# Semaphore waits of the general attention path moved from loop heads to loop tails, and the sync engine's fast-path pair loop unrolled

A Trainium2 kernel in raw Bass, reviewed for correctness before it was run.

## The reference

~~~python
import numpy as np
import jax
import jax.numpy as jnp
def _softmax(x, axis=-1):
    return jax.nn.softmax(x, axis=axis)
def _gelu(x):
    return jax.nn.gelu(x, approximate=True)
def _silu(x):
    return jax.nn.silu(x)
def _sigmoid(x):
    return jax.nn.sigmoid(x)
def _layernorm(x, axis=-1, eps=1e-05):
    m = jnp.mean(x, axis=axis, keepdims=True)
    v = jnp.var(x, axis=axis, keepdims=True)
    return (x - m) / jnp.sqrt(v + eps)
def _scatter_add(tgt, idx, src, axis=0):
    return tgt.at[idx].add(src)
def _segment_sum(src, seg, n):
    return jax.ops.segment_sum(src, seg, n)
kernel_name = 'mk_cond_seq_d1_seqx_r4_a2fa7e'
def setup_inputs(seed: int=0):
    np.random.seed(seed)
    _w = jnp.asarray
    def _rec_inputs():
        import jax
        import jax.numpy as jnp
        _rk = jax.random.key(seed)
        x = -0.0002928 + 1 * jax.random.normal(jax.random.fold_in(_rk, 1), (2, 1024, 256), jnp.float32)
        _lenS = 1024 - jax.random.randint(jax.random.fold_in(_rk, 7), (2,), 0, max(1, 1024 // 4) + 1, jnp.int32)
        _lenS2 = 1024 - jax.random.randint(jax.random.fold_in(_rk, 8), (2,), 0, max(1, 1024 // 4) + 1, jnp.int32)
        cond_1024 = 0.0061147 + 1.02565 * jax.random.normal(jax.random.fold_in(_rk, 11), (2, 256), jnp.float32)
        _validS = jnp.arange(1024)[None, :] < _lenS[:, None]
        _validS2 = jnp.arange(1024)[None, :] < _lenS2[:, None]
        _causal = jnp.tril(jnp.ones((1024, 1024), dtype=bool))
        mask_BxS_bk0 = jnp.logical_not(jnp.broadcast_to(_validS[:, :], (2, 1024)))
        return (x, cond_1024, mask_BxS_bk0)
    x, cond_1024, mask_BxS_bk0 = _rec_inputs()
    def _L0_cond_setup():
        import jax, jax.numpy as jnp
        import numpy as np
        B, N, C = (4, 256, 256)
        H = 16
        D = C // H
        FF = 4 * C
        EPS = 1e-05
        def _layernorm(x):
            mu = jnp.mean(x, axis=-1, keepdims=True)
            var = jnp.mean(jnp.square(x - mu), axis=-1, keepdims=True)
            return (x - mu) * jax.lax.rsqrt(var + EPS)
        def _modulate(x, shift, scale):
            return x * (1.0 + scale[:, None, :]) + shift[:, None, :]
        def _attention(x, node_mask, qkv_w, proj_w, proj_b):
            b, n, c = x.shape
            qkv = (x @ qkv_w).reshape(b, n, 3, H, D)
            q, k, v = jnp.moveaxis(qkv, 2, 0)
            q = q.transpose(0, 2, 1, 3)
            k = k.transpose(0, 2, 1, 3)
            v = v.transpose(0, 2, 1, 3)
            scale = D ** (-0.5)
            scores = jnp.einsum('bhnd,bhmd->bhnm', q, k) * scale
            mask = node_mask[:, None, None, :]
            scores = jnp.where(mask, scores, -jnp.inf)
            attn = jax.nn.softmax(scores, axis=-1)
            out = jnp.einsum('bhnm,bhmd->bhnd', attn, v)
            out = out.transpose(0, 2, 1, 3).reshape(b, n, c)
            return out @ proj_w + proj_b
        def _mlp(x, fc1_w, fc1_b, fc2_w, fc2_b):
            h = jax.nn.gelu(x @ fc1_w + fc1_b, approximate=False)
            return h @ fc2_w + fc2_b
        key = jax.random.key(seed)
        ks = jax.random.split(key, 16)
        s = 0.02
        return {'x': jax.random.normal(ks[0], (B, N, C), jnp.float32), 'c': jax.random.normal(ks[1], (B, C), jnp.float32), 'node_mask': jax.random.randint(ks[2], (B, N), 0, 2) > 0, 'qkv_w': jax.random.normal(ks[3], (C, 3 * C), jnp.float32) * s, 'proj_w': jax.random.normal(ks[4], (C, C), jnp.float32) * s, 'proj_b': jnp.zeros((C,), jnp.float32), 'fc1_w': jax.random.normal(ks[5], (C, FF), jnp.float32) * s, 'fc1_b': jnp.zeros((FF,), jnp.float32), 'fc2_w': jax.random.normal(ks[6], (FF, C), jnp.float32) * s, 'fc2_b': jnp.zeros((C,), jnp.float32), 'ada1_w': jax.random.normal(ks[7], (C, C), jnp.float32) * s, 'ada1_b': jnp.zeros((C,), jnp.float32), 'ada2_w': jax.random.normal(ks[8], (C, 6 * C), jnp.float32) * s, 'ada2_b': jnp.zeros((6 * C,), jnp.float32)}
    _L0_cond_all = _L0_cond_setup()
    _L0_cond_in = {k: v for k, v in _L0_cond_all.items() if k in ('qkv_w', 'proj_w', 'proj_b', 'fc1_w', 'fc1_b', 'fc2_w', 'fc2_b', 'ada1_w', 'ada1_b', 'ada2_w', 'ada2_b')}
    del _L0_cond_all
    return {'x': x, 'cond_1024': cond_1024, 'mask_BxS_bk0': mask_BxS_bk0, 'L0_cond_qkv_w': _L0_cond_in['qkv_w'], 'L0_cond_proj_w': _L0_cond_in['proj_w'], 'L0_cond_proj_b': _L0_cond_in['proj_b'], 'L0_cond_fc1_w': _L0_cond_in['fc1_w'], 'L0_cond_fc1_b': _L0_cond_in['fc1_b'], 'L0_cond_fc2_w': _L0_cond_in['fc2_w'], 'L0_cond_fc2_b': _L0_cond_in['fc2_b'], 'L0_cond_ada1_w': _L0_cond_in['ada1_w'], 'L0_cond_ada1_b': _L0_cond_in['ada1_b'], 'L0_cond_ada2_w': _L0_cond_in['ada2_w'], 'L0_cond_ada2_b': _L0_cond_in['ada2_b']}
def reference(x, cond_1024, mask_BxS_bk0, L0_cond_qkv_w, L0_cond_proj_w, L0_cond_proj_b, L0_cond_fc1_w, L0_cond_fc1_b, L0_cond_fc2_w, L0_cond_fc2_b, L0_cond_ada1_w, L0_cond_ada1_b, L0_cond_ada2_w, L0_cond_ada2_b):
    import jax
    import jax.numpy as jnp
    def _L0_cond_ref(x, c, node_mask, qkv_w, proj_w, proj_b, fc1_w, fc1_b, fc2_w, fc2_b, ada1_w, ada1_b, ada2_w, ada2_b):
        import jax, jax.numpy as jnp
        import numpy as np
        B, N, C = (4, 256, 256)
        H = 16
        D = C // H
        FF = 4 * C
        EPS = 1e-05
        def _layernorm(x):
            mu = jnp.mean(x, axis=-1, keepdims=True)
            var = jnp.mean(jnp.square(x - mu), axis=-1, keepdims=True)
            return (x - mu) * jax.lax.rsqrt(var + EPS)
        def _modulate(x, shift, scale):
            return x * (1.0 + scale[:, None, :]) + shift[:, None, :]
        def _attention(x, node_mask, qkv_w, proj_w, proj_b):
            b, n, c = x.shape
            qkv = (x @ qkv_w).reshape(b, n, 3, H, D)
            q, k, v = jnp.moveaxis(qkv, 2, 0)
            q = q.transpose(0, 2, 1, 3)
            k = k.transpose(0, 2, 1, 3)
            v = v.transpose(0, 2, 1, 3)
            scale = D ** (-0.5)
            scores = jnp.einsum('bhnd,bhmd->bhnm', q, k) * scale
            mask = node_mask[:, None, None, :]
            scores = jnp.where(mask, scores, -jnp.inf)
            attn = jax.nn.softmax(scores, axis=-1)
            out = jnp.einsum('bhnm,bhmd->bhnd', attn, v)
            out = out.transpose(0, 2, 1, 3).reshape(b, n, c)
            return out @ proj_w + proj_b
        def _mlp(x, fc1_w, fc1_b, fc2_w, fc2_b):
            h = jax.nn.gelu(x @ fc1_w + fc1_b, approximate=False)
            return h @ fc2_w + fc2_b
        ada = jax.nn.silu(c @ ada1_w + ada1_b) @ ada2_w + ada2_b
        shift_msa, scale_msa, gate_msa, shift_mlp, scale_mlp, gate_mlp = jnp.split(ada, 6, axis=1)
        attn_out = _attention(x, node_mask, qkv_w, proj_w, proj_b)
        x = x + gate_msa[:, None, :] * _modulate(_layernorm(attn_out), shift_msa, scale_msa)
        mlp_out = _mlp(x, fc1_w, fc1_b, fc2_w, fc2_b)
        x = x + gate_mlp[:, None, :] * _modulate(_layernorm(mlp_out), shift_mlp, scale_mlp)
        return x
    x = _L0_cond_ref(x, cond_1024, mask_BxS_bk0, L0_cond_qkv_w, L0_cond_proj_w, L0_cond_proj_b, L0_cond_fc1_w, L0_cond_fc1_b, L0_cond_fc2_w, L0_cond_fc2_b, L0_cond_ada1_w, L0_cond_ada1_b, L0_cond_ada2_w, L0_cond_ada2_b)
    return x
_drawn_inputs = setup_inputs
def setup_inputs(seed=0):
    import zlib
    import numpy as np
    out = dict(_drawn_inputs(seed))
    spreads = {'L0_cond_proj_b': (0.0, 0.1),
     'L0_cond_fc1_b': (0.0, 0.28),
     'L0_cond_fc2_b': (0.0, 0.1),
     'L0_cond_ada1_b': (0.0, 0.319),
     'L0_cond_ada2_b': (0.0, 0.1)}
    factors = {}
    for name, (base, spread) in spreads.items():
        noise = np.random.default_rng([zlib.crc32(name.encode()), seed]).standard_normal(out[name].shape)
        drawn = base * np.exp(spread * noise) if base else spread * noise
        out[name] = jnp.asarray(drawn.astype(out[name].dtype))
    for name, factor in factors.items():
        out[name] = (out[name] * factor).astype(out[name].dtype)
    return out
~~~

## The kernel before

This version passed the check below.

Parts that the change does not touch are left out, as marked.

~~~python
from contextlib import ExitStack
import numpy as np
import concourse.bass as bass
from concourse import mybir
F32 = mybir.dt.float32
BF16 = mybir.dt.bfloat16
I32 = mybir.dt.int32
U8 = mybir.dt.uint8
ALU = mybir.AluOpType
ACT = mybir.ActivationFunctionType
AX = mybir.AxisListType
NB, S, C, H = 2, 1024, 256, 16
D = C // H
FF = 4 * C
EPS = 1e-5
P = 128
KC = C // P
HC = P // D
T = NB * S
BLK = 512
KB = 256
NKB = S // KB
KEYS_FAST = KB
KT = KB // P
UNITS = NB * H // 4
QT = S // P
CHUNKS = 8
ROWS = 100
ONE_ROW, MAX_ROW = 96, 97
MASKED = 1.0e30
Q_PARTS = (0, 1, 2, 0, 1, 0)
K_PARTS = (0, 0, 0, 1, 1, 2)
def cond_block(nc, xT, x, cT, mask, mask_cols, ident, wqkv, wp, bp, w1, b1, w2, b2, wa1, ba1, wa2, ba2, out):
    ot_dram = nc.dram_tensor("attention_rows", (UNITS, P, S), F32, kind="Internal").ap()
    with ExitStack() as ctx:
        def sb(name, shape, dt):
            return ctx.enter_context(nc.sbuf_tensor(name, shape, dt))
        def sem(name):
            return ctx.enter_context(nc.semaphore(name))
# ... lines 40 to 81 left out
        identb = sb("identb", [P, P], BF16)
        mask8 = sb("mask8", [P, NB * QT], U8)
        maskc = sb("maskc", [P, NB, QT], F32)
        maskb = sb("maskb", [P, NB, KT], F32)
        mrow8 = sb("mrow8", [1, NB, S], U8)
# ... lines 87 to 89 left out
        flag = sb("flag", [1, 1], I32)
        nmax = sb("nmax", [P, 2, 4, QT], F32)
        nmsp = sb("nmsp", [P, 2, 3, 4 * QT], BF16)
        nmrest = sb("nmrest", [P, 2, 4 * QT], F32)
        nmT = sb("nmT", [96, 2, P], BF16)
        nmall = sb("nmall", [P, UNITS, 4 * QT], F32)
        PS = ctx.enter_context(nc.psum_tensor("PS", [P, 8, BLK], F32))
        hid = [view(r_qst, 4096 * i, [FF // P, BLK]) for i in range(2)]
# ... lines 98 to 129 left out
        ot_dma, nd_dma = [sem("ot_dma0"), sem("ot_dma1")], sem("nd_dma")
        recip_done, attn_ready = sem("recip_done"), sem("attn_ready")
        flag_step = sem("flag_step")
        sp_passed = sem("sp_passed")
        dve_step = sem("dve_step")
        g_x, g_proj, g_hi, g_mid, g_lo, g_kdma = (sem(n) for n in ("g_x", "g_proj", "g_hi", "g_mid", "g_lo", "g_kdma"))
        g_mx, g_red, g_min = (sem(n) for n in ("g_mx", "g_red", "g_min"))
        g_nm, g_nmT, g_nmTe, g_mdma = (sem(n) for n in ("g_nm", "g_nmT", "g_nmTe", "g_mdma"))
        g_rest, g_vm, g_vcol, g_vu, g_zero, g_zdma, g_old = (sem(n) for n in (
            "g_rest", "g_vm", "g_vcol", "g_vu", "g_zero", "g_zdma", "g_old"))
        g_st, g_exp, g_pv, g_add, g_store = (sem(n) for n in ("g_st", "g_exp", "g_pv", "g_add", "g_store"))
        xb_loaded, out_dma = [sem("xb_loaded0"), sem("xb_loaded1")], [sem("out_dma0"), sem("out_dma1")]
        y1_mm, x1T_mm, fc1_mm, fc2_mm = (sem(n) for n in ("y1_mm", "x1T_mm", "fc1_mm", "fc2_mm"))
# ... lines 143 to 146 left out
        ITEMS = [("q", 0, 0, 0), ("q", 0, 0, 1), ("k", 0), ("k", 1), ("v", 0), ("v", 1), ("q", 0, 1, 0), ("q", 0, 1, 1),
                 ("q", 1, 0, 0), ("q", 1, 0, 1), ("q", 1, 1, 0), ("q", 1, 1, 1)]
        SPLITS = [it for it in ITEMS if it[0] != "v"]
        bank_of = {it: n % 8 for n, it in enumerate(ITEMS)}
        N_Q = len(Q_PARTS) * 16
        G_KDMA = 16 * NB * (KC * len(K_PARTS) + 1)
        def parts_of(item):
            if item[0] == "k":
                return ksp[:, item[1]]
            _, b, c, half = item
            return qsp[:, (2 * b + c) % 2, :, half * BLK:(half + 1) * BLK]
        def slot(u, qt, pair):
            return 2 * QT * u + 2 * qt + pair
        def chunk_of(k):
            return k // 4, k // 2 % 2, k % 2
        block = ctx.enter_context(nc.Block())
        def sp_wait(signal, value):
            nc.sync.wait_ge(signal, value)
            nc.sync.sem_inc(sp_passed, 1)
        def general_sp(sp, xv, k_rows):
            xg = xTs[:, :, 0:NB * KB].rearrange("p k (b t) -> p k b t", b=NB)
            def project(k, kb):
                sp_wait(g_proj, k)
                for b in range(NB):
                    sp.dma_start(xg[:, :, b, :], xv[:, :, b, bass.ds(kb * KB, KB)]).then_inc(g_x, 16)
                sp_wait(g_lo, k + 1)
                for b in range(NB):
                    for c in range(KC):
                        k_rows(b, c, g_kdma)
                    sp.dma_start(kst[ONE_ROW:ONE_ROW + 1, H * b:H * (b + 1), :],
                                 mbias[0:1, b:b + 1, bass.ds(kb * KB, KB)].to_broadcast([1, H, KB])).then_inc(g_kdma, 16)
                sp_wait(g_kdma, G_KDMA * (k + 1))
            with sp.Fori(0, NKB) as kb:
                sp_wait(g_mx, 2 * QT * UNITS * kb)
                project(kb, kb)
            with sp.Fori(0, UNITS) as u:
                sp_wait(g_nmTe, u + 1)
                sp.dma_start(qst[MAX_ROW:ROWS, bass.ds(4 * u, 4), :], nmT[:, 0, :]).then_inc(g_mdma, 16)
                sp_wait(g_mdma, 16 * (u + 1))
            sp.wait_ge(g_zero, 1)
            with sp.Fori(0, UNITS) as u:
                sp.dma_start(ot_dram[bass.ds(u, 1), :, :].rearrange("o p t -> (o p) t"), ots[:, 0, :]).then_inc(g_zdma, 16)
                sp_wait(g_zdma, 16 * (u + 1))
            with sp.Fori(0, NKB) as kb:
                project(kb + NKB, kb)
                with sp.Fori(0, UNITS) as u:
                    row = ot_dram[bass.ds(u, 1), :, :].rearrange("o p t -> (o p) t")
                    sp.dma_start(ots[:, 0, :], row).then_inc(g_old, 16)
                    sp_wait(g_add, 2 * UNITS * kb + 2 * u + 2)
                    sp.dma_start(row, ots[:, 1, :]).then_inc(g_store, 16)
                    sp_wait(g_store, 16 * UNITS * kb + 16 * u + 16)
            with sp.Fori(0, 4) as v:
                rows = ot_dram[bass.ds(2 * v, 2), :, :].rearrange("g (i r) t -> (g i) r t", r=2 * D)
                sp_wait(attn_ready, v)
                sp.dma_start(numer[:, :], rows[:, 0:D, :]).then_inc(nd_dma, 16)
                sp.dma_start(denom[:, :], rows[:, D:2 * D, :]).then_inc(nd_dma, 16)
        def general_pe(pe, scores, scores_T, with_v):
            def project(k, with_values):
                pe.wait_ge(g_x, 32 * k + 32)
                pe.wait_ge(g_rest, k)
                xg = xTs[:, :, 0:NB * KB]
                for c in range(KC):
                    for kc in range(KC):
                        last = nc.tensor.matmul(PS[:, c, :], wqkvs[:, kc, C + P * c:C + P * (c + 1)], xg[:, kc, :],
                                                start=kc == 0, stop=kc == KC - 1)
                if with_values:
                    for b in range(NB):
                        for kt in range(KT):
                            for kc in range(KC):
                                last = nc.tensor.matmul(PS[:, 2 + b, kt * C:(kt + 1) * C],
                                                        xg[:, kc, KB * b + P * kt:KB * b + P * (kt + 1)],
                                                        wqkvs[:, kc, 2 * C:3 * C], start=kc == 0, stop=kc == KC - 1)
                last.then_inc(g_proj, 1)
            pe.wait_ge(q_ready, 4)
            with pe.Fori(0, NKB) as kb:
                project(kb, False)
                with pe.Fori(0, UNITS) as u:
                    n = 2 * QT * UNITS * kb + 2 * QT * u
                    pe.wait_ge(g_kdma, G_KDMA * kb + G_KDMA)
                    pe.wait_ge(g_red, n)
                    for qt in range(QT):
                        for pr in range(2):
                            if qt >= 1:
                                pe.wait_ge(g_red, n + 2 * qt + pr - 1)
                            for i in range(2):
                                last = scores(PS[:, 4 + pr, KB * i:KB * (i + 1)], u, 2 * pr + i, qt)
                            last.then_inc(g_mx, 1)
            with pe.Fori(0, UNITS) as u:
                pe.wait_ge(g_nm, 5 * u + 5)
                nc.tensor.transpose(PS[0:96, 6, 0:P // 2].bitcast(BF16), nmsp[:, 0, :, :].rearrange("p s m -> p (s m)"),
                                    identb[:, :]).then_inc(g_nmT, 1)
            pe.wait_ge(g_mdma, 16 * UNITS)
            with pe.Fori(0, NKB) as kb:
                pe.wait_ge(g_exp, CHUNKS * UNITS * kb)
                project(kb + NKB, True)
                with pe.Fori(0, UNITS) as u:
                    n = CHUNKS * UNITS * kb + CHUNKS * u
                    pe.wait_ge(g_kdma, G_KDMA * (kb + NKB) + G_KDMA)
                    pe.wait_ge(g_vm, kb + 1)
                    pe.wait_ge(g_vu, UNITS * kb + u + 1)
                    for k in range(CHUNKS):
                        scores_T(k % 2, u, k).then_inc(g_st, 1)
                        pe.wait_ge(g_exp, n + k + 1)
                        if k % 4 == 0:
                            pe.wait_ge(g_add, 2 * UNITS * kb + 2 * u + k // 4)
                        with_v(k, 0).then_inc(g_pv, 1)
        def general_dve(dve, split_maxima, reciprocals):
            def parts_of_k(k):
                dve.wait_ge(g_hi, k + 1)
                nc.vector.tensor_tensor(rest[:, :, :], PS[:, 0:2, :], ksp[:, :, 0, :], ALU.subtract).then_inc(g_rest, 1)
                dve.wait_ge(g_rest, k + 1)
                nc.vector.tensor_copy(ksp[:, :, 1, :], rest[:, :, :]).then_inc(g_mid, 1)
                dve.wait_ge(g_mid, k + 1)
                nc.vector.tensor_tensor(ksp[:, :, 2, :], rest[:, :, :], ksp[:, :, 1, :], ALU.subtract).then_inc(g_lo, 1)
            nc.vector.memset(nmall[:, :, :], 3.0e38).then_inc(g_min, 1)
            with dve.Fori(0, NKB) as kb:
                parts_of_k(kb)
                with dve.Fori(0, UNITS) as u:
                    n = 2 * QT * UNITS * kb + 2 * QT * u
                    dve.wait_ge(g_min, UNITS * kb + u + 1)
                    for qt in range(QT):
                        for pr in range(2):
                            dve.wait_ge(g_mx, n + 2 * qt + pr + 1)
                            nc.vector.tensor_reduce(nmax[:, 0, 2 * pr:2 * pr + 2, qt],
                                                    PS[:, 4 + pr, :].rearrange("p (i t) -> p i t", i=2),
                                                    AX.X, ALU.max, negate=True).then_inc(g_red, 1)
                    dve.wait_ge(g_red, n + 2 * QT)
                    old = nmall[:, bass.ds(u, 1), :].rearrange("p o m -> p (o m)")
                    nc.vector.tensor_tensor(old, old, nmax[:, 0, :, :].rearrange("p i t -> p (i t)"), ALU.min).then_inc(g_min, 1)
            dve.wait_ge(g_min, NKB * UNITS + 1)
            with dve.Fori(0, UNITS) as u:
                split_maxima(nmall[:, bass.ds(u, 1), :].rearrange("p o m -> p (o m)"), 0, g_nm, 5 * u)
                dve.wait_ge(g_nmT, u + 1)
                dve.wait_ge(g_mdma, 16 * u)
                nc.vector.tensor_copy(nmT[:, 0, :], PS[0:96, 6, 0:P // 2].bitcast(BF16)).then_inc(g_nmTe, 1)
            nc.vector.memset(ots[:, 0, :], 0.0).then_inc(g_zero, 1)
            with dve.Fori(0, NKB) as kb:
                parts_of_k(kb + NKB)
                nc.vector.tensor_copy(maskb[:, :, :], maskc[:, :, bass.ds(kb * KT, KT)]).then_inc(g_vcol, 1)
                dve.wait_ge(g_vcol, kb + 1)
                for b in range(NB):
                    for kt in range(KT):
                        nc.vector.tensor_scalar(vaug[:, 4 * b:4 * (b + 1), kt, :, 0:D],
                                                PS[:, 2 + b, C * kt:C * (kt + 1)].rearrange("p (g i d) -> p g i d", i=4, d=D),
                                                maskb[:, b, kt:kt + 1], None, ALU.mult)
                        for g in range(4):
                            last = nc.vector.tensor_copy(vaug[:, 4 * b + g, kt, :, D:2 * D],
                                                         maskb[:, b, kt:kt + 1][:, :, None].to_broadcast([P, 4, D]))
                last.then_inc(g_vm, 1)
                with dve.Fori(0, UNITS) as u:
                    for half in range(2):
                        dve.wait_ge(g_pv, CHUNKS * UNITS * kb + CHUNKS * u + 4 * half + 4)
                        if half == 0:
                            dve.wait_ge(g_old, 16 * UNITS * kb + 16 * u + 16)
                        nc.vector.tensor_tensor(ots[:, 1, BLK * half:BLK * (half + 1)], PS[:, 7, :],
                                                ots[:, 0, BLK * half:BLK * (half + 1)], ALU.add).then_inc(g_add, 1)
            with dve.Fori(0, 4) as v:
                reciprocals(v + 1)
        @block.sync
        def _(sp):
# ... lines 307 to 326 left out
            def stack_k(b, c):
                sp.wait_ge(lo_done, SPLITS.index(("k", c)) + 1)
                k_rows(b, c, k_dma)
            stack_q(0, 0)
            stack_k(0, 0)
            stack_k(0, 1)
            stack_k(1, 0)
            stack_k(1, 1)
            sp.wait_ge(rows_dma, 16 * (NB + 1))
            sp.wait_ge(k_dma, NB * KC * 16 * len(K_PARTS))
            sp.wait_ge(q_dma[0], N_Q)
            sp.sem_inc(q_ready, 1)
            for v in range(1, 4):
                stack_q(v // 2, v % 2)
                sp.wait_ge(q_dma[v], N_Q)
                sp.sem_inc(q_ready, 1)
            def load_rows(v):
                rows = ot_dram[bass.ds(2 * v, 2), :, :].rearrange("g (i r) t -> (g i) r t", r=2 * D)
                sp.dma_start(numer[:, :], rows[:, 0:D, :]).then_inc(nd_dma, 16)
                sp.dma_start(denom[:, :], rows[:, D:2 * D, :]).then_inc(nd_dma, 16)
            def pair(v, first=False, last=False):
                for j in range(2):
                    if not (last and j == 1):
                        sp_wait(nmT_evac, 2 * v + j + 2)
                        sp.dma_start(qst[MAX_ROW:ROWS, bass.ds(8 * v + 4 * j + 4, 4), :],
                                     nmT[:, (j + 1) % 2, :]).then_inc(m_dma, 16)
                    if j == 0 and not first:
                        sp_wait(ot_dma[0], 16 * v)
                        sp_wait(ot_dma[1], 16 * v)
                        sp_wait(attn_ready, v - 1)
                        load_rows(v - 1)
                    sp_wait(ot_evac, 4 * v + 2 * j + 2)
                    sp.dma_start(ot_dram[bass.ds(2 * v + j, 1), :, :].rearrange("o p t -> (o p) t"),
                                 ots[:, j, :]).then_inc(ot_dma[j], 16)
            with nc.sync.register("sp_flag") as r:
                sp.wait_ge(consts, 3)
                sp.reg_load(r, flag[0:1, 0:1])
                with sp.If_eq(r, 0):
                    sp.wait_ge(nmT_evac, 1)
                    sp.dma_start(qst[MAX_ROW:ROWS, 0:4, :], nmT[:, 0, :]).then_inc(m_dma, 16)
                    pair(0, first=True)
                    with sp.Fori(1, 3) as v:
                        pair(v)
                    pair(3, last=True)
                    sp.wait_ge(ot_dma[0], 64)
                    sp.wait_ge(ot_dma[1], 64)
                    sp.wait_ge(attn_ready, 3)
                    load_rows(3)
                with sp.If_ne(r, 0):
                    general_sp(sp, xT.rearrange("(k p) (b t) -> p k b t", p=P, b=NB), k_rows)
            xd = x.rearrange("(t p) c -> p t c", p=P)
            od = out.rearrange("(t p) c -> p t c", p=P)
            sp.wait_ge(attn_ready, 4)
            for t in range(2):
                sp.dma_start(xb[t][:, :, :], xd[:, 4 * t:4 * t + 4, :]).then_inc(xb_loaded[t], 16)
            for t in range(4):
                if t < 2:
                    sp.wait_ge(x1_done, t + 1)
                    sp.dma_start(xb[t][:, :, :], xd[:, 4 * t + 8:4 * t + 12, :]).then_inc(xb_loaded[t], 16)
                sp.wait_ge(fin_done, t + 1)
                sp.dma_start(od[:, 4 * t:4 * t + 4, :], fin[t % 2][:, :, :]).then_inc(out_dma[t % 2], 16)
            for s_ in out_dma:
                sp.wait_ge(s_, 32)
        @block.gpsimd
        def _(pool):
            nc.gpsimd.memset(kst[96:ROWS, :, :], 1.0).then_inc(rows_set, 1)
            pool.wait_ge(rows_set, 1)
            pool.wait_ge(consts, 4)
            for u in range(UNITS):
                for kt in range(KT):
                    last = nc.gpsimd.tensor_copy(
                        vaug[:, u, kt, :, D:2 * D],
                        maskc[:, u // 4, QT - KT + kt:QT - KT + kt + 1][:, :, None].to_broadcast([P, 4, D]))
            last.then_inc(vmask_done, 1)
            for n, it in enumerate(SPLITS):
                pool.wait_ge(mid_done, n + 1)
                parts = parts_of(it)
                nc.gpsimd.tensor_tensor(parts[:, 2, :], rest[:, n % 2, :], parts[:, 1, :], ALU.subtract).then_inc(lo_done, 1)
            def normalise(v, n):
                pool.wait_ge(recip_done, n)
                nc.gpsimd.tensor_tensor(attn[:, bass.ds(v, 1), :].rearrange("p o t -> p (o t)"),
                                        numer[:, :], denom[:, :], ALU.mult).then_inc(attn_ready, 1)
            def take_v(u, at, signal):
                src = vaug[:, bass.ds(u, 1), :, :, :].rearrange("p o k i d -> p (o k) (i d)")
                nc.gpsimd.tensor_copy(vunit[:, at, :, :], src).then_inc(signal, 1)
            pool.wait_ge(v_evac, NB * KT)
            pool.wait_ge(vmask_done, 1)
            with nc.gpsimd.register("pool_flag") as r:
                pool.reg_load(r, flag[0:1, 0:1])
                with pool.If_eq(r, 0):
                    take_v(0, 0, vunit_set)
                    take_v(1, 1, vunit_set)
                    with pool.Fori(1, 4) as v:
                        for j in range(2):
                            pool.wait_ge(pv_done, 2 * CHUNKS * v + CHUNKS * (j - 1))
                            take_v(2 * v + j, j, vunit_set)
                        normalise(v - 1, v)
                    normalise(3, 4)
                with pool.If_ne(r, 0):
                    with pool.Fori(0, NKB) as kb:
                        with pool.Fori(0, UNITS) as u:
                            pool.wait_ge(g_vm, kb + 1)
                            pool.wait_ge(g_pv, CHUNKS * UNITS * kb + CHUNKS * u)
                            take_v(u, 0, g_vu)
                    with pool.Fori(0, 4) as v:
                        normalise(v, v + 1)
            pool.wait_ge(mods_set, 10)
            def finish(t):
                b = t // 2
                pool.wait_ge(z2_done, t + 1)
                if t >= 2:
                    pool.wait_ge(out_dma[t % 2], 16)
                nc.gpsimd.tensor_tensor(fin[t % 2][:, :, :], y2[:, :, :],
                                        mods[:, b, 4:5, :].to_broadcast([P, 4, C]), ALU.mult).then_inc(fin_scaled, 1)
                if t >= 1:
                    pool.wait_ge(fin_done, t)
                nc.gpsimd.tensor_tensor(resid[:, :, :], x1[t % 2][:, :, :],
                                        mods[:, b, 3:4, :].to_broadcast([P, 4, C]), ALU.add).then_inc(resid_set, 1)
                pool.wait_ge(fin_scaled, t + 1)
                pool.wait_ge(resid_set, t + 1)
                nc.gpsimd.tensor_tensor(fin[t % 2][:, :, :], fin[t % 2][:, :, :], resid[:, :, :],
                                        ALU.add).then_inc(fin_done, 1)
            for t in range(4):
                b = t // 2
                pool.wait_ge(xb_loaded[t % 2], 16 * (t // 2 + 1))
                nc.gpsimd.tensor_tensor(xb[t % 2][:, :, :], xb[t % 2][:, :, :],
                                        mods[:, b, 0:1, :].to_broadcast([P, 4, C]), ALU.add).then_inc(xb_set, 1)
                pool.wait_ge(z1_done, t + 1)
                if t >= 2:
                    pool.wait_ge(fin_done, t - 1)
                nc.gpsimd.tensor_tensor(x1[t % 2][:, :, :], y1[:, :, :],
                                        mods[:, b, 1:2, :].to_broadcast([P, 4, C]), ALU.mult).then_inc(x1_scaled, 1)
                pool.wait_ge(xb_set, t + 1)
                pool.wait_ge(x1_scaled, t + 1)
                nc.gpsimd.tensor_tensor(x1[t % 2][:, :, :], x1[t % 2][:, :, :], xb[t % 2][:, :, :],
                                        ALU.add).then_inc(x1_done, 1)
# ... lines 463 to 466 left out
        def _(pe):
# ... lines 468 to 509 left out
            def scores(bank, u, i, tile):
                return nc.tensor.matmul(bank, qst[0:MAX_ROW, bass.ds(4 * u + i, 1), P * tile:P * (tile + 1)].rearrange("p o t -> p (o t)"),
                                        kst[0:MAX_ROW, bass.ds(4 * u + i, 1), :].rearrange("p o t -> p (o t)"),
                                        start=True, stop=True)
            def scores_T(slot_, u, k):
                half, pr, kt = chunk_of(k)
                for i in range(2):
                    h = 4 * u + 2 * pr + i
                    last = nc.tensor.matmul(PS[:, 2 * slot_ + i, :],
                                            kst[0:ROWS, bass.ds(h, 1), P * kt:P * (kt + 1)].rearrange("p o t -> p (o t)"),
                                            qst[0:ROWS, bass.ds(h, 1), BLK * half:BLK * (half + 1)].rearrange("p o t -> p (o t)"),
                                            start=True, stop=True)
                return last
            def with_v(k, at):
# ... lines 524 to 535 left out
            def transpose_maxima(u, at):
                pe.wait_ge(nm_split, 5 * u + 5)
                nc.tensor.transpose(PS[0:96, 6, 0:P // 2].bitcast(BF16), nmsp[:, at, :, :].rearrange("p s m -> p (s m)"),
                                    identb[:, :]).then_inc(nmT_done, 1)
            def unit(v, j, first=False, last=False):
                u = 2 * v + j
                for k in range(CHUNKS):
                    if k == 0:
                        pe.wait_ge(m_dma, 16 * u + 16)
                    if not (first and k < 2):
                        pe.wait_ge(exp_done, CHUNKS * u + k - 1)
                    scores_T(k % 2, u, k).then_inc(st_done, 1)
                    if k < 4 and not (last and j == 1):
                        maxima(u + 1, k + 4)
                    if k >= 4 and not last:
                        if k == 4 and j == 0:
                            pe.wait_ge(q_ready, v + 2)
                        maxima(u + 2, k - 4)
                    if k == 0 and not first:
                        products(u - 1, (j + 1) % 2, CHUNKS - 1)
                    if k > 0:
                        products(u, j, k - 1)
                    if k == 4 and not (last and j == 1):
                        transpose_maxima(u + 1, (j + 1) % 2)
            def products(u, at, k):
                pe.wait_ge(exp_done, CHUNKS * u + k + 1)
                if k == 0:
                    pe.wait_ge(vunit_set, u + 1)
# ... lines 564 to 566 left out
            with nc.tensor.register("pe_flag") as r:
# ... lines 568 to 571 left out
                with pe.If_eq(r, 0):
                    for qt in range(QT):
                        for pr in range(2):
                            if slot(0, qt, pr) >= 2:
# ... lines 576 to 581 left out
                    transpose_maxima(0, 0)
                    unit(0, 0, first=True)
                    unit(0, 1)
                    with pe.Fori(1, 3) as v:
                        unit(v, 0)
                        unit(v, 1)
                    unit(3, 0, last=True)
                    unit(3, 1, last=True)
                    products(7, 1, CHUNKS - 1)
                with pe.If_ne(r, 0):
                    general_pe(pe, scores, scores_T, with_v)
            pe.wait_ge(mlp_loaded, 16 * 6)
            def project_out(t):
                pe.wait_ge(attn_ready, 2 * (t // 2) + 2)
                for tile in range(4):
                    if tile % 2 == 0 and t >= 1:
# ... lines 598 to 645 left out
        def _(act):
# ... lines 647 to 654 left out
            for it in ITEMS:
                if it[0] == "v":
# ... lines 657 to 659 left out
                    for kt in range(KT):
                        nc.scalar.activation(vaug[:, 4 * b:4 * (b + 1), kt, :, 0:D],
                                             PS[:, bank_of[it], C * kt:C * (kt + 1)].rearrange("p (g i d) -> p g i d", i=4, d=D),
                                             ACT.Copy, scale=maskc[:, b, QT - KT + kt:QT - KT + kt + 1]).then_inc(v_evac, 1)
                    continue
                act.wait_ge(proj_done, SPLITS.index(it) + 1)
# ... lines 666 to 676 left out
            def exps(slot_, k, signal):
                nc.scalar.activation(probs[:, k % 4, :, :], PS[:, 2 * slot_:2 * slot_ + 2, :], ACT.Exp,
                                     scale=float(D) ** -0.5).then_inc(signal, 1)
            def rows_out(v, j, half, first):
                q = 4 * v + 2 * j + half
                act.wait_ge(pv_done, 4 * q + 4)
                if half == 0 and not first:
                    act.wait_ge(ot_dma[j], 16 * v)
                nc.scalar.copy(ots[:, j, BLK * half:BLK * (half + 1)], PS[:, 7, :]).then_inc(ot_evac, 1)
            def unit(v, j, first=False):
                u = 2 * v + j
                for k in range(CHUNKS):
                    act.wait_ge(st_done, CHUNKS * u + k + 1)
                    if not (first and j == 0 and k < 4):
                        act.wait_ge(pv_done, CHUNKS * u + k - 3)
                    exps(k % 2, k, exp_done)
                    if k == 0 and not (first and j == 0):
                        rows_out(v if j else v - 1, 1 - j, 1, first)
                    if k == 4:
                        rows_out(v, j, 0, first)
            with nc.scalar.register("act_flag") as r:
                act.wait_ge(consts, 3)
                act.reg_load(r, flag[0:1, 0:1])
                with act.If_eq(r, 0):
                    unit(0, 0, first=True)
                    unit(0, 1, first=True)
                    with act.Fori(1, 4) as v:
                        unit(v, 0)
                        unit(v, 1)
                    rows_out(3, 1, 1, False)
                with act.If_ne(r, 0):
                    def high_parts(k):
                        act.wait_ge(g_proj, k + 1)
                        act.wait_ge(g_kdma, G_KDMA * k)
                        nc.scalar.copy(ksp[:, :, 0, :], PS[:, 0:2, :]).then_inc(g_hi, 1)
                    with act.Fori(0, NKB) as kb:
                        high_parts(kb)
                    with act.Fori(0, NKB) as kb:
                        high_parts(kb + NKB)
                        with act.Fori(0, UNITS) as u:
                            n = CHUNKS * UNITS * kb + CHUNKS * u
                            for k in range(CHUNKS):
                                act.wait_ge(g_st, n + k + 1)
                                act.wait_ge(g_pv, n + k)
                                exps(k % 2, k, g_exp)
            act.wait_ge(mlp_loaded, 16 * 6)
            def x1T_out(t):
                for c in range(KC):
                    act.wait_ge(x1T_mm, 2 * t + c + 1)
                    nc.scalar.copy(x1T[t % 2][:, c, :], PS[:, 2 + c, :]).then_inc(x1T_set, 1)
            x1T_out(0)
            for t in range(4):
                for f in range(FF // P):
                    act.wait_ge(fc1_mm, FF // P * t + f + 1)
                    if t >= 2 and f == 0:
                        act.wait_ge(fc2_mm, 2 * t - 2)
                    nc.scalar.activation(hid[t % 2][:, f, :], PS[:, 4 + f % 2, :], ACT.Gelu,
                                         bias=b1s[:, f:f + 1]).then_inc(gelu_done, 1)
                if t < 3:
                    x1T_out(t + 1)
        @block.vector
        def _(dve):
            steps = [0]
            def step(ins):
                steps[0] += 1
                ins.then_inc(dve_step, 1)
# ... lines 743 to 791 left out
            def maxima(u, at, qt):
                for pr in range(2):
                    dve.wait_ge(mx_done, slot(u, qt, pr) + 1)
                    nc.vector.tensor_reduce(nmax[:, at, 2 * pr:2 * pr + 2, qt],
                                            PS[:, 4 + pr, :].rearrange("p (i t) -> p i t", i=2),
                                            AX.X, ALU.max, negate=True).then_inc(red_done, 1)
            def split(u, at):
                dve.wait_ge(red_done, slot(u, QT - 1, 1) + 1)
                split_maxima(nmax[:, at, :, :].rearrange("p i t -> p (i t)"), at, nm_split, 5 * u)
            def transposed(u, at, first=False):
                dve.wait_ge(nmT_done, u + 1)
                if not first:
                    dve.wait_ge(m_dma, 16 * u - 16)
                nc.vector.tensor_copy(nmT[:, at, :], PS[0:96, 6, 0:P // 2].bitcast(BF16)).then_inc(nmT_evac, 1)
            def unit(v, j, first=False, last=False):
                u = 2 * v + j
                for k in range(CHUNKS):
                    if k < 4 and not (last and j == 1):
                        maxima(u + 1, 1 - j, k + 4)
                    if k == 3 and not (last and j == 1):
                        split(u + 1, 1 - j)
                    if k >= 4 and not last:
                        maxima(u + 2, j, k - 4)
                    if k == 4 and not (last and j == 1):
                        transposed(u + 1, 1 - j, first and j == 0)
                    if k == 5 and j == 1 and not first:
                        reciprocals(v)
            def reciprocals(n):
                dve.wait_ge(nd_dma, 32 * n)
                nc.vector.reciprocal(denom[:, :], denom[:, :]).then_inc(recip_done, 1)
            with nc.vector.register("dve_flag") as r:
                dve.wait_ge(consts, 3)
                dve.reg_load(r, flag[0:1, 0:1])
                with dve.If_eq(r, 0):
                    for qt in range(QT):
                        maxima(0, 0, qt)
                    split(0, 0)
                    for qt in range(4):
                        maxima(1, 1, qt)
                    transposed(0, 0, first=True)
                    unit(0, 0, first=True)
                    unit(0, 1, first=True)
                    with dve.Fori(1, 3) as v:
                        unit(v, 0)
                        unit(v, 1)
                    unit(3, 0, last=True)
                    unit(3, 1, last=True)
                    reciprocals(4)
                with dve.If_ne(r, 0):
# ... lines 841 to 880 left out
INPUTS = ("xT", "x", "cT", "mask", "mask_cols", "ident", "wqkv", "wp", "bp", "w1", "b1", "w2", "b2", "wa1", "ba1", "wa2", "ba2")
def kernel(x, cond_1024, mask_BxS_bk0, L0_cond_qkv_w, L0_cond_proj_w, L0_cond_proj_b, L0_cond_fc1_w, L0_cond_fc1_b,
# ... lines 883 to 889 left out
    arrays = {
        "xT": tokens.T, "x": tokens, "cT": np.asarray(cond_1024).T, "mask": mask,
        "mask_cols": mask.reshape(NB * QT, P).T, "ident": np.eye(P, dtype=np.float32),
        "wqkv": np.concatenate([qk, qkv[:, 2 * C:]], axis=1), "wp": L0_cond_proj_w, "bp": L0_cond_proj_b,
        "w1": L0_cond_fc1_w, "b1": np.asarray(L0_cond_fc1_b).reshape(FF // P, P).T, "w2": L0_cond_fc2_w, "b2": L0_cond_fc2_b,
        "wa1": L0_cond_ada1_w, "ba1": np.asarray(L0_cond_ada1_b).reshape(KC, P).T, "wa2": L0_cond_ada2_w, "ba2": L0_cond_ada2_b,
    }
    arrays = {n: np.ascontiguousarray(a) for n, a in arrays.items()}
    nc = bacc.Bacc("TRN2", target_bir_lowering=False, num_devices=1)
    aps = [nc.dram_tensor(f"in_{n}", arrays[n].shape, mybir.dt.from_np(arrays[n].dtype), kind="ExternalInput").ap()
           for n in INPUTS]
    result = nc.dram_tensor("result", (T, C), F32, kind="ExternalOutput").ap()
# ... lines 902 to 905 left out
~~~

## The change

The rewrite removes every wait whose value is zero on a loop's first trip. Waits that guarded buffer reuse at the head of a trip now stand at the tail and ask for that trip's own count. Waits already implied by another chain of semaphores are dropped. On the fast path, `pair(1)` and `pair(2)` are written out so that `pair(1)` can skip the `attn_ready` wait of zero.

~~~diff
--- before.py
+++ after.py
@@ -165,9 +165,8 @@
             nc.sync.sem_inc(sp_passed, 1)
         def general_sp(sp, xv, k_rows):
             xg = xTs[:, :, 0:NB * KB].rearrange("p k (b t) -> p k b t", b=NB)
             def project(k, kb):
-                sp_wait(g_proj, k)
                 for b in range(NB):
                     sp.dma_start(xg[:, :, b, :], xv[:, :, b, bass.ds(kb * KB, KB)]).then_inc(g_x, 16)
                 sp_wait(g_lo, k + 1)
                 for b in range(NB):
@@ -176,10 +175,10 @@
                     sp.dma_start(kst[ONE_ROW:ONE_ROW + 1, H * b:H * (b + 1), :],
                                  mbias[0:1, b:b + 1, bass.ds(kb * KB, KB)].to_broadcast([1, H, KB])).then_inc(g_kdma, 16)
                 sp_wait(g_kdma, G_KDMA * (k + 1))
             with sp.Fori(0, NKB) as kb:
-                sp_wait(g_mx, 2 * QT * UNITS * kb)
                 project(kb, kb)
+                sp_wait(g_mx, 2 * QT * UNITS * kb + 2 * QT * UNITS)
             with sp.Fori(0, UNITS) as u:
                 sp_wait(g_nmTe, u + 1)
                 sp.dma_start(qst[MAX_ROW:ROWS, bass.ds(4 * u, 4), :], nmT[:, 0, :]).then_inc(g_mdma, 16)
                 sp_wait(g_mdma, 16 * (u + 1))
@@ -196,15 +195,14 @@
                     sp.dma_start(row, ots[:, 1, :]).then_inc(g_store, 16)
                     sp_wait(g_store, 16 * UNITS * kb + 16 * u + 16)
             with sp.Fori(0, 4) as v:
                 rows = ot_dram[bass.ds(2 * v, 2), :, :].rearrange("g (i r) t -> (g i) r t", r=2 * D)
-                sp_wait(attn_ready, v)
                 sp.dma_start(numer[:, :], rows[:, 0:D, :]).then_inc(nd_dma, 16)
                 sp.dma_start(denom[:, :], rows[:, D:2 * D, :]).then_inc(nd_dma, 16)
+                sp_wait(attn_ready, v + 1)
         def general_pe(pe, scores, scores_T, with_v):
             def project(k, with_values):
                 pe.wait_ge(g_x, 32 * k + 32)
-                pe.wait_ge(g_rest, k)
                 xg = xTs[:, :, 0:NB * KB]
                 for c in range(KC):
                     for kc in range(KC):
                         last = nc.tensor.matmul(PS[:, c, :], wqkvs[:, kc, C + P * c:C + P * (c + 1)], xg[:, kc, :],
@@ -222,23 +220,22 @@
                 project(kb, False)
                 with pe.Fori(0, UNITS) as u:
                     n = 2 * QT * UNITS * kb + 2 * QT * u
                     pe.wait_ge(g_kdma, G_KDMA * kb + G_KDMA)
-                    pe.wait_ge(g_red, n)
                     for qt in range(QT):
                         for pr in range(2):
                             if qt >= 1:
                                 pe.wait_ge(g_red, n + 2 * qt + pr - 1)
                             for i in range(2):
                                 last = scores(PS[:, 4 + pr, KB * i:KB * (i + 1)], u, 2 * pr + i, qt)
                             last.then_inc(g_mx, 1)
+                    pe.wait_ge(g_red, n + 2 * QT)
             with pe.Fori(0, UNITS) as u:
                 pe.wait_ge(g_nm, 5 * u + 5)
                 nc.tensor.transpose(PS[0:96, 6, 0:P // 2].bitcast(BF16), nmsp[:, 0, :, :].rearrange("p s m -> p (s m)"),
                                     identb[:, :]).then_inc(g_nmT, 1)
             pe.wait_ge(g_mdma, 16 * UNITS)
             with pe.Fori(0, NKB) as kb:
-                pe.wait_ge(g_exp, CHUNKS * UNITS * kb)
                 project(kb + NKB, True)
                 with pe.Fori(0, UNITS) as u:
                     n = CHUNKS * UNITS * kb + CHUNKS * u
                     pe.wait_ge(g_kdma, G_KDMA * (kb + NKB) + G_KDMA)
@@ -246,11 +243,11 @@
                     pe.wait_ge(g_vu, UNITS * kb + u + 1)
                     for k in range(CHUNKS):
                         scores_T(k % 2, u, k).then_inc(g_st, 1)
                         pe.wait_ge(g_exp, n + k + 1)
-                        if k % 4 == 0:
-                            pe.wait_ge(g_add, 2 * UNITS * kb + 2 * u + k // 4)
                         with_v(k, 0).then_inc(g_pv, 1)
+                        if k % 4 == 3:
+                            pe.wait_ge(g_add, 2 * UNITS * kb + 2 * u + k // 4 + 1)
         def general_dve(dve, split_maxima, reciprocals):
             def parts_of_k(k):
                 dve.wait_ge(g_hi, k + 1)
                 nc.vector.tensor_tensor(rest[:, :, :], PS[:, 0:2, :], ksp[:, :, 0, :], ALU.subtract).then_inc(g_rest, 1)
@@ -276,10 +273,10 @@
             dve.wait_ge(g_min, NKB * UNITS + 1)
             with dve.Fori(0, UNITS) as u:
                 split_maxima(nmall[:, bass.ds(u, 1), :].rearrange("p o m -> p (o m)"), 0, g_nm, 5 * u)
                 dve.wait_ge(g_nmT, u + 1)
-                dve.wait_ge(g_mdma, 16 * u)
                 nc.vector.tensor_copy(nmT[:, 0, :], PS[0:96, 6, 0:P // 2].bitcast(BF16)).then_inc(g_nmTe, 1)
+                dve.wait_ge(g_mdma, 16 * u + 16)
             nc.vector.memset(ots[:, 0, :], 0.0).then_inc(g_zero, 1)
             with dve.Fori(0, NKB) as kb:
                 parts_of_k(kb + NKB)
                 nc.vector.tensor_copy(maskb[:, :, :], maskc[:, :, bass.ds(kb * KT, KT)]).then_inc(g_vcol, 1)
@@ -343,18 +340,19 @@
             def load_rows(v):
                 rows = ot_dram[bass.ds(2 * v, 2), :, :].rearrange("g (i r) t -> (g i) r t", r=2 * D)
                 sp.dma_start(numer[:, :], rows[:, 0:D, :]).then_inc(nd_dma, 16)
                 sp.dma_start(denom[:, :], rows[:, D:2 * D, :]).then_inc(nd_dma, 16)
-            def pair(v, first=False, last=False):
+            def pair(v, first=False, second=False, last=False):
                 for j in range(2):
                     if not (last and j == 1):
                         sp_wait(nmT_evac, 2 * v + j + 2)
                         sp.dma_start(qst[MAX_ROW:ROWS, bass.ds(8 * v + 4 * j + 4, 4), :],
                                      nmT[:, (j + 1) % 2, :]).then_inc(m_dma, 16)
                     if j == 0 and not first:
                         sp_wait(ot_dma[0], 16 * v)
                         sp_wait(ot_dma[1], 16 * v)
-                        sp_wait(attn_ready, v - 1)
+                        if not second:
+                            sp_wait(attn_ready, v - 1)
                         load_rows(v - 1)
                     sp_wait(ot_evac, 4 * v + 2 * j + 2)
                     sp.dma_start(ot_dram[bass.ds(2 * v + j, 1), :, :].rearrange("o p t -> (o p) t"),
                                  ots[:, j, :]).then_inc(ot_dma[j], 16)
@@ -364,10 +362,10 @@
                 with sp.If_eq(r, 0):
                     sp.wait_ge(nmT_evac, 1)
                     sp.dma_start(qst[MAX_ROW:ROWS, 0:4, :], nmT[:, 0, :]).then_inc(m_dma, 16)
                     pair(0, first=True)
-                    with sp.Fori(1, 3) as v:
-                        pair(v)
+                    pair(1, second=True)
+                    pair(2)
                     pair(3, last=True)
                     sp.wait_ge(ot_dma[0], 64)
                     sp.wait_ge(ot_dma[1], 64)
                     sp.wait_ge(attn_ready, 3)
@@ -425,10 +423,10 @@
                 with pool.If_ne(r, 0):
                     with pool.Fori(0, NKB) as kb:
                         with pool.Fori(0, UNITS) as u:
                             pool.wait_ge(g_vm, kb + 1)
-                            pool.wait_ge(g_pv, CHUNKS * UNITS * kb + CHUNKS * u)
                             take_v(u, 0, g_vu)
+                            pool.wait_ge(g_pv, CHUNKS * UNITS * kb + CHUNKS * u + CHUNKS)
                     with pool.Fori(0, 4) as v:
                         normalise(v, v + 1)
             pool.wait_ge(mods_set, 10)
             def finish(t):
@@ -706,9 +704,8 @@
                     rows_out(3, 1, 1, False)
                 with act.If_ne(r, 0):
                     def high_parts(k):
                         act.wait_ge(g_proj, k + 1)
-                        act.wait_ge(g_kdma, G_KDMA * k)
                         nc.scalar.copy(ksp[:, :, 0, :], PS[:, 0:2, :]).then_inc(g_hi, 1)
                     with act.Fori(0, NKB) as kb:
                         high_parts(kb)
                     with act.Fori(0, NKB) as kb:
@@ -716,10 +713,10 @@
                         with act.Fori(0, UNITS) as u:
                             n = CHUNKS * UNITS * kb + CHUNKS * u
                             for k in range(CHUNKS):
                                 act.wait_ge(g_st, n + k + 1)
-                                act.wait_ge(g_pv, n + k)
                                 exps(k % 2, k, g_exp)
+                                act.wait_ge(g_pv, n + k + 1)
             act.wait_ge(mlp_loaded, 16 * 6)
             def x1T_out(t):
                 for c in range(KC):
                     act.wait_ge(x1T_mm, 2 * t + c + 1)
~~~

## The check

The check is the build for the chip, then a run in the instruction-level simulator with its race detector on. The run must end, and the outputs must be finite and agree with the reference within bounds. The ways it can end:

A. it passes
B. a data race: two accesses to the same memory (SBUF, PSUM or DRAM) that nothing orders, a PSUM bank conflict among them
C. a semaphore race: a wait that different increments can meet, or an increment or clear that is not ordered with a wait and can change what the wait sees
D. deadlock or hang: instructions wait on each other for ever, whether the build finds the cycle, the simulator stops, or the run times out
E. NaN or inf turns up in an output or on the way
F. wrong values: finite, but they differ from the reference by more than the check allows
G. a read of memory that was never written or still holds another tile's data, or an access out of bounds
H. the build refuses the kernel: no space, an operand or instruction that the hardware rules do not allow, or a check of the builder such as low-precision accumulation
I. the chip stops the program with an error

## The review, before the run

**Which path runs.** The mask keeps only keys at or past `_lenS`, at most 256 at the end of each row. That matches `KEYS_FAST = KB`, so `flag` should be 0 and only the `pair` edit should execute. The general path must still build, and it is traced below as if it ran.

**Fast path, SP.**
- The old `Fori(1, 3)` ran v = 1 and 2, and the new code calls `pair(1, second=True)` and `pair(2)`.
- At v = 1 the dropped wait was `sp_wait(attn_ready, 0)`, which ordered nothing. At v = 2 the wait for 1 remains, so `load_rows(1)` still follows the first normalise.
- The waits on `ot_dma` for 16*v and `ot_evac` for 4v+2j+2 are unchanged.
- Integer offsets in `bass.ds` were already used by `pair(0)` and `pair(3)`.
- `sp_passed` gets one increment fewer. No visible line waits on it.

**`xg`, without `sp_wait(g_proj, k)`.** Project k-1 ends only after `sp_wait(g_lo, k)`. `g_lo` follows `g_mid`, `g_rest`, `g_hi` and `g_proj` >= k, so PE has finished reading before the next DMA. At k = 0 the old wait was for 0.

**PSUM banks 0 and 1, without `pe.wait_ge(g_rest, k)`.** PE waits for `g_x` >= 32k+32. Those DMAs are issued after SP saw `g_lo` >= k, hence after the DVE subtraction and the ACT copy. The wait asks for the full sum of both DMAs, which is what the Trainium skill's "DMA: Bandwidth & Descriptors" page requires for landed data.

**`ksp`, without `act.wait_ge(g_kdma, G_KDMA * k)`.** ACT needs `g_proj` >= k+1, which needs project k's `g_x` DMAs. SP issued those after `sp_wait(g_kdma, G_KDMA * k)` at the end of project k-1. The stacking DMAs have finished reading.

**`kst`.** The tail wait on `g_mx` asks for 128(kb+1), and PE adds 16 per unit over 8 units, so the count is exact. It now also covers the last trip before phase two. In phase two the `g_add` wait in SP's unit loop covers it as before.

**Banks 4 and 5.** The PE tail waits for `g_red` >= n+16, which equals the next unit's n. DVE needs only `g_mx` and its own `g_min` to get there, so nothing circles back.

**Banks 0 to 3 in phase two.** The dropped wait was 64*kb on `g_exp`. PE already waits for `g_exp` >= n+k+1 in every chunk. The last chunk of the last unit gives 64(kb+1), so it is subsumed.

**Bank 7.** After chunks 3 and 7 PE waits for `g_add` 2u+1 and 2u+2 (plus 16*kb). DVE supplies these after `g_pv` reaches 4 and 8 within the unit. `with_v(k, 0).then_inc(g_pv, 1)` precedes the wait, so PE cannot hold back the increment it needs. DVE's `g_old` comes from an SP load that does not wait on this unit's PE work.

**`probs` and `vunit`.** ACT waits after exp k for `g_pv` n+k+1. PE needs only `g_exp` n+k+1, already given, and at chunk 0 it has already passed `g_vu`. Pool takes unit u first and then waits for its 8 products. Neither closes a cycle.

**`nmT`, `numer` and `denom`.** DVE raises `g_nmTe` before its tail wait on `g_mdma` 16u+16, and SP's DMA depends only on `g_nmTe`. SP waits for `attn_ready` v+1 after issuing both loads, while DVE waits for `nd_dma` 32(v+1) and Pool for DVE's `recip_done` v+1.

**Build and numerics.** Several register-valued waits now end a loop body on PE, ACT, DVE and Pool. The same kinds of expression were used before, and SP already ends its block with waits. No shape, dtype, layout or arithmetic changes, and no new unwritten read appears.

**Least trust.** The place that deserves it most is the set of dropped waits in `project` and `high_parts`, where order rests on a chain through four engines. Each link of that chain is present.

Chances: A 0.91, B 0.025, C 0.02, D 0.02, E 0.003, F 0.007, G 0.005, H 0.008, I 0.002.

Forecast: A

## The result

The version passed the check.

## Which parts matter

Each of these was run through the same check:

- the change without its part at lines 200 to 226 (from `sp_wait(attn_ready, v)`) of the kernel before: passed the check
- the change without its part at lines 429 to 722 (from `pool.wait_ge(g_pv, CHUNKS * UNITS * kb + CHUNKS * u)`) of the kernel before: passed the check

## Why

On the general path, two kinds of edit were made to the waits: waits moved from a trip's head to its tail with the count raised by one trip, and waits dropped because another chain already gives the order.

**Fast path.** Only SP's `pair` calls change. `pair(1, second=True)` drops `sp_wait(attn_ready, v - 1)`, which asked for 0 there. `pair(2)` keeps it and asks for 1, so `numer` and `denom` are not reloaded before the first `normalise`. Skipping the wait in `pair(2)` too would have removed the wait that orders that reload directly.

**`xg` and PSUM banks 0 and 1.** Each `project` on SP contains `sp_wait(g_lo, k + 1)`. DVE raises `g_lo` only after `g_mid`, `g_rest` and `g_hi`. ACT raises `g_hi` only after `g_proj`, which is the completion of PE's last matmul. The next `xg` load is therefore issued after PE has read the old tokens. PE's next write waits for `g_x` at 32k+32, which needs that load. This covers both dropped waits, on `g_proj` and on `g_rest`. In this chain both rest on that `g_lo` wait.

**`ksp`.** ACT's copy for project k needs `g_proj` at k+1. That needs `g_x` loads which SP issues only after the `g_kdma` wait at the end of the project before, whose count is `G_KDMA * k`. `G_KDMA` is 16·2·(2·6+1) = 416. The stacking transfers have finished reading `ksp` by then.

**`kst`.** PE adds 2 · 8 · 8 = 128 to `g_mx` per outer trip. The tail asks for 128·kb + 128, so the next project cannot overwrite keys that scores still read. Moving the line to the tail with the old count would have let it pass a whole trip early.

**Bank 7.** In code order PE runs `with_v(k, 0).then_inc(g_pv, 1)` and then, for k = 3 and 7, waits for `g_add`. DVE waits for `g_pv` at 4 or 8 within the unit, adds, and then raises `g_add`. The increment DVE needs therefore precedes PE's wait. The raised count left at the old place, before `with_v` of chunk 0, would have had PE waiting on DVE while DVE waited for chunk 3.

**Other moved waits.** ACT raises `g_exp` before its tail wait on `g_pv`. Pool raises `g_vu` before its own. DVE raises `g_nmTe` before waiting on `g_mdma`, and SP's transfer needs only `g_nmTe`. Each wait stands after the increment its partner needs.

**What the evidence leaves open.** The whole change passed. So did the change without its part at lines 200 to 226, and without its part at lines 429 to 722. The restored waits neither repair nor break anything the check sees.

The mask keeps keys from `_lenS` on, at most 256 at the end of each row, which fits `KEYS_FAST`. The code that sets `flag` is left out above, so which branch ran is inferred. If the fast path ran, the general path was built but its waits were never exercised. Its safety then rests on the trace above. No run shown is known to have had `flag` nonzero, and none with the slips named here is shown.

## On a chip

The Trainium skill's DMA page says a transfer's data has landed only at the full semaphore count; the traced waits on `g_x`, `g_kdma` and `g_mdma` ask for full counts, so those waits give no reason to expect a chip failure. How the general branch behaves on a chip is open: no run shown establishes that the branch executed, and no chip run is shown.

## The review in hindsight

The forecast was right. It rested on seeing that `pair(1)` drops a wait for 0 and, for the general path, on following each dropped wait to a chain that replaces it, for example "`g_lo` follows `g_mid`, `g_rest`, `g_hi` and `g_proj` >= k", and on checking for the moved waits that the partner's increment comes first, as in "`with_v(k, 0).then_inc(g_pv, 1)` precedes the wait, so PE cannot hold back the increment it needs." The counts it worked out, 128 per outer trip for `g_mx` and 64 for `g_exp`, agree with the loops.

It also saw that the inputs should take the fast path, so that only the `pair` edit would execute, and traced the general path anyway. That the fast path ran remains an inference from the mask, since the code that sets `flag` is left out. The two runs with a part removed do not test the chains one by one.

## What to carry to other kernels

When a reuse wait moves from the head of a trip to its tail, raise its count by exactly one trip, and check that the increment the other engine needs stands before the wait in code order. When a wait is dropped as redundant, name each link of the semaphore chain that replaces it, from the last reader to the next writer. Work out which branch the inputs take, because a pass says little about waits in a branch that may not have run.
